# A change to a kernel

A Trainium2 kernel in raw Bass. Each change is traced through the code before it is run; then its result is given, and at the end why.

## The inputs

From the reference program:

~~~python
kernel_name = 'mk_gnn_preln_d2_gnn_r32_5f8c25'
~~~

The reference program's inputs, by name, type and shape:

~~~text
x: float32 [50000, 256]
src: int32 [75000]
dst: int32 [75000]
L0_gnn_W: float32 [3, 256, 256]
L0_gnn_al: float32 [3, 8, 32]
L0_gnn_ar: float32 [3, 8, 32]
L0_gnn_b: float32 [3, 256]
L1_gnn_Wq: float32 [256, 256]
L1_gnn_bq: float32 [256]
L1_gnn_Wk: float32 [256, 256]
L1_gnn_bk: float32 [256]
L1_gnn_Wv: float32 [256, 256]
L1_gnn_bv: float32 [256]
L1_gnn_Wo: float32 [256, 256]
L1_gnn_bo: float32 [256]
~~~

## The kernel

This version passes the check below. Parts that the changes do not touch are left out, as marked.

~~~python
import concourse.bass as bass
from concourse import mybir
from contextlib import ExitStack
F32 = mybir.dt.float32
BF16 = mybir.dt.bfloat16
F16 = mybir.dt.float16
I32 = mybir.dt.int32
ALU = mybir.AluOpType
ACT = mybir.ActivationFunctionType
AX = mybir.AxisListType
N = 50000
E = 75000
F = 256
HEADS = 8
HD = F // HEADS
P = 128
BATCH = 7
NBK = 392
NBATCH = NBK // BATCH
ROW = F + HEADS
T = 588
# ... lines 22 to 24 left out
    def __init__(self, eng, sem, per=0, turn=0, base=0):
        self.eng, self.sem, self.per, self.k = eng, sem, per, 0
# ... lines 27 to 35 left out
class Scope:
# ... lines 37 to 39 left out
    def sb(self, name, shape, dt=F32):
        return self.ctx.enter_context(self.nc.sbuf_tensor(f"{self.tag}_{name}", shape, dt))
    def ps(self, name, shape, dt=F32):
        return self.ctx.enter_context(self.nc.psum_tensor(f"{self.tag}_{name}", shape, dt))
    def sem(self, name):
        self.sems.append(self.ctx.enter_context(self.nc.semaphore(f"{self.tag}_{name}")))
        return self.sems[-1]
# ... lines 47 to 50 left out
                def _(sp):
                    for sem in self.sems:
                        sp.sem_clear(sem)
# ... lines 54 to 57 left out
        block = ctx.enter_context(nc.Block())
        @block.gpsimd
        def _(pool):
            pool.memset(k.ones[:], 1.0).then_inc(filled, 1)
            pool.iota(k.iota_f[:], pattern=[[1, P]], base=0, channel_multiplier=0,
                      allow_small_or_imprecise_dtypes=True).then_inc(filled, 1)
            pool.wait_ge(filled, 2)
            pool.affine_select(out=k.ident[:], in_=k.ones[:], compare_op=ALU.is_equal, fill=0.0,
                               base=0, pattern=[[1, P]], channel_multiplier=-1).then_inc(filled, 1)
            pool.affine_select(out=k.tri_f[:], in_=k.ones[:], compare_op=ALU.is_gt, fill=0.0,
                               base=0, pattern=[[1, P]], channel_multiplier=-1).then_inc(filled, 1)
        @block.vector
        def _(dve):
            dve.wait_ge(filled, 4)
            dve.tensor_copy(k.ones_b[:], k.ones[:]).then_inc(cast, 1)
            dve.wait_ge(cast, 1)
class Constants:
    def __init__(self, s):
        self.pool_dma = [s.sem(f"pool_dma{i}") for i in range(4)]
        self.pool_count = [0] * 4
# ... lines 78 to 82 left out
        self.ones_b = s.sb("ones_b", [P, P], BF16)
NP = NBK * P
# ... lines 85 to 97 left out
        self.last = s.sb(f"last{tag}", [P, NBK])
# ... lines 99 to 108 left out
class Beside:
    def __init__(self, one):
        self.one, self.n, self.due, self.pace = one, 0, 0.0, 0.0
    def more(self, n):
        for _ in range(min(n, NBK - self.n)):
# ... lines 114 to 122 left out
RP = 4
def sort_and_project(nc, k, src, dst, graphs, x, table):
    W = HALO + T
    NG = 2
    BC = 4
    NT = 4 * P + 1
    with ExitStack() as ctx:
# ... lines 130 to 134 left out
        place = s.sb("place", [P, T])
# ... lines 136 to 140 left out
        rows = s.sb("rows", [P, 1])
# ... lines 142 to 154 left out
        before = s.sb("before", [P, NG * 2, NT], BF16)
# ... lines 156 to 169 left out
        xin = s.sb("xin", [P, RP, BATCH, F])
# ... lines 171 to 179 left out
        stats_ready, variances, roots, inverted, scaled, hid, hid_turned, hid_copied, multiplied, taken = (s.sem(n) for n in (
            "stats_ready", "variances", "roots", "inverted", "scaled", "hid", "hid_turned", "hid_copied", "multiplied",
            "taken"))
        x_loaded = [s.sem(f"x_loaded{i}") for i in range(RP)]
        table_stored = [s.sem(f"table_stored{i}") for i in range(2)]
# ... lines 185 to 195 stand in the diff
        @block.sync
        def _(sp):
            sp.wait_ge(cleared, 2)
# ... lines 199 to 208 left out
            def store(a):
                sp.wait_ge(taken, (a.i + 1) * BATCH + 1)
                sp.dma_start(table[bass.ds(a.i * (BATCH * P), BATCH * P), :].rearrange("(b p) f -> p b f", p=P),
                             rows_out[:, a.q]).then_inc(table_stored[a.q], 16)
            def first():
                for h in range(RP):
                    load(Batch(0, h, ring=RP))
            def batch(a, after):
                if after >= RP:
                    load(a.plus(RP))
                store(a)
            turns = NBATCH // RP
# ... lines 221 to 229 left out
            for q in range(2):
                sp.wait_ge(table_stored[q], 16 * (NBATCH // 2))
        @block.gpsimd
        def _(pool):
# ... lines 234 to 245 left out
            pool.memset(both[:], 0.0).then_inc(counted, 1)
            pool.wait_ge(counted, 10)
            pool.wait_ge(sorted_, 1)
# ... lines 249 to 255 stand in the diff
                for i in range(BC):
                    for r in range(2):
                        c = g * BC + i
# ... lines 259 to 271 stand in the diff
                i, b = n // BATCH, n % BATCH
                if b == 0:
                    dve.wait_ge(scaled, i + 1)
                dve.wait_ge(hid_turned, n)
                dve.tensor_scalar(hidden[:, n % RP, :], xin[:, i % RP, b, :], rstd[:, i % RP, b:b + 1], move[:, i % RP, b:b + 1],
                                  ALU.mult, ALU.add).then_inc(hid, 1)
            def statistics(n):
                i, b = n // BATCH, n % BATCH
                if b == 0:
                    dve.wait_ge(x_loaded[i % RP], (i // RP + 1) * 32)
                dve.bn_stats(stats[:, i % RP, b, :], xin[:, i % RP, b, :]).then_inc(stats_ready, 1)
            def variance(i):
                dve.wait_ge(stats_ready, (i + 1) * BATCH + i)
                dve.sem_inc(passed, 1)
# ... lines 286 to 541 left out
        def _(act):
# ... lines 543 to 557 left out
            def first():
                for h in range(2):
                    root(Batch(0, h, ring=RP))
                act.sem_inc(hid_copied, RP - 1)
                rectify(Batch(0, 0, ring=RP), 0)
                act.sem_inc(taken, 1)
            def batch(a, after):
                for b in range(BATCH):
                    ahead(rectify, a, b, 1, after)
                    take(a, b)
                if after >= 2:
                    root(a.plus(2))
# ... lines 570 to 640 left out
def load_weights(nc, k, W, al, ar, b, w_o, b_o):
    L = 3
    with ExitStack() as ctx:
# ... lines 644 to 649 left out
        loaded, chain, moved = s.sem("loaded"), s.sem("chain"), s.sem("moved")
        split = s.sem("split")
        block = ctx.enter_context(nc.Block())
        @block.sync
        def _(sp):
# ... lines 655 to 661 left out
            sp.dma_start(k.b2_row[:], b[2:3].to_broadcast([P, F])).then_inc(loaded, 16)
            sp.dma_start(k.w_o[:], w_o.rearrange("(c p) n -> p c n", p=P)).then_inc(loaded, 16)
            sp.dma_start(rest[:], b_o.rearrange("(o n) -> o n", o=1)).then_inc(loaded, 16)
# ... lines 665 to 671 left out
        def _(dve):
# ... lines 673 to 684 left out
            for j, r in enumerate((rest[:], rest2[:])):
                for i in range(3):
                    ch.link(dve.tensor_copy(part[:, j, i, :], r))
# ... lines 688 to 694 stand in the diff
        block = ctx.enter_context(nc.Block())
        @block.sync
# ... lines 697 to 703 stand in the diff
        v = x[bass.ds(i * (BATCH * P), BATCH * P), :].rearrange("(b p) f -> p b f", p=P)
        sp.dma_start(to[:, 0:a, :], v[:, 0:a, :]).then_inc(loaded, 16)
        sp.dma_start(to[:, a:BATCH, :], v[:, a:BATCH, :]).then_inc(loaded, 16)
    else:
        n0 = (NBATCH - 1) * BATCH * P
        sp.dma_start(to[:, 0:a, :], x[n0:n0 + a * P, :].rearrange("(b p) f -> p b f", p=P)).then_inc(loaded, 16)
        sp.dma_start(to[0:TAIL_REST, a, :], x[n0 + a * P:N, :]).then_inc(loaded, 16)
RG = 4
# ... lines 712 to 714 left out
TURNS = 4
class Batch:
    def __init__(self, turn, h, i=None, ring=RG, size=BATCH):
        self.turn, self.h, self.ring, self.size = turn, h, ring, size
        self.i = turn * ring + h if i is None else i
        self.s, self.q, self.round = h % ring, h % 2, turn + h // ring
        self.pairs = turn * (ring // 2) + h // 2
    def plus(self, d):
        return Batch(self.turn, self.h + d, self.i + d, self.ring, self.size)
    def n(self, b):
        return self.i * self.size + b, (self.h * self.size + b) % 2
def ahead(one, a, b, d, after):
    if b + d < a.size:
        if after >= 0:
            one(a, b + d)
    elif after >= 1:
        one(a.plus(1), b + d - a.size)
def over_batches(eng, first, batch, batches=NBATCH, ring=RG, size=BATCH):
    first()
    looped = batches // ring - 1
    with eng.Fori(0, looped) as turn, eng.register() as number:
        for h in range(ring):
            eng.reg_mov(number, turn * ring + h)
            i = eng.snap(number, min_val=0, max_val=looped * ring - 1)
            batch(Batch(turn, h, i, ring, size), ring)
    left = batches - looped * ring
    for h in range(left):
        batch(Batch(looped, h, ring=ring, size=size), left - 1 - h)
class EdgeSoftmax:
    STEPS = 9
    def __init__(self, nc, k, s, graph, scale):
# ... lines 746 to 760 left out
        self.passed = s.sem("soft_passed")
        self.walled = [s.sem(f"walled{i}") for i in range(RG)]
# ... lines 763 to 827 left out
        last = self.graph.last[:, bass.ds(a.i * BATCH, BATCH)]
        return dve.tensor_tensor(to, self.share[:].rearrange("p (b h) -> p b h", h=HEADS),
                                 last.unsqueeze(2).to_broadcast([P, BATCH, HEADS]), ALU.subtract)
class OneHot:
    def __init__(self, nc, k, s, graph):
        self.nc, self.k, self.graph = nc, k, graph
        self.rows = s.sb("onehot", [P, RG, BATCH, P])
# ... lines 835 to 850 left out
    def copy(self, act, a, g):
        act.wait_ge(self.turned, a.i * 2 + (g + 1))
        n = G0 if g == 0 else BATCH - G0
        self.nc.scalar.copy(self.cols[:, g, 0:n, :].rearrange("p b n -> p (b n)"),
                            self.p_turn[:, 0:n * P]).then_inc(self.copied, 1)
def gat_layer(nc, k, graph, table_in, layer, table_out):
    with ExitStack() as ctx:
        s = Scope(nc, ctx, f"gat{layer}")
        rows = k.rows[:].rearrange("p (s b j c) -> p s b j c", s=RG, b=BATCH, j=2)
        place = s.sb("place", [P, RG, BATCH], I32)
        logit = s.sb("logit", [P, 2, BH])
        mean = s.sb("mean", [P, 2, F])
        mean_t = s.sb("mean_t", [P, TURNS, 2, P])
        out_rows = s.sb("out_rows", [P, 2, BATCH, ROW])
# ... lines 865 to 869 left out
        p_next = [s.ps(f"p_next{i}", [P, 512]) for i in range(2)]
# ... lines 871 to 874 left out
        gathered, before = k.pool_dma[0:RG], k.pool_count[0:RG]
        loaded = [s.sem(f"loaded{i}") for i in range(RG)]
        stored = [s.sem(f"stored{i}") for i in range(2)]
        block = ctx.enter_context(nc.Block())
        turns = NBATCH // RG
        def ring(a, b):
            return (a.h * BATCH + b) % TURNS
        each_er = p_er[:, 0:BATCH * 2 * HEADS].rearrange("p (b c) -> p b c", c=2 * HEADS)
        @block.gpsimd
        def _(pool):
            def gather(a):
                pool.wait_ge(placed, a.i + 1)
                for b in range(BATCH):
                    pool.wait_ge(averaged, a.n(b)[0] + 1)
                    pool.sem_inc(passed, 1)
                    pool.indirect_dma_start(rows[:, a.s, b, 0, :], None, table_in,
                                            bass.IndirectOffsetOnAxis(place[:, a.s, b:b + 1], 0),
                                            bounds_check=N - 1, oob_is_err=False).then_inc(gathered[a.s], 16)
# ... lines 893 to 907 left out
            def first():
                for h in range(RG):
                    soft.load_walls(sp, Batch(0, h))
                for h in range(RG):
                    sp.wait_ge(averaged, (h + 1) * BATCH)
                    load_own(Batch(0, h))
            def batch(a, after):
                if after >= RG:
                    sp.wait_ge(averaged, (a.i + 1) * BATCH + AHEAD)
                    load_own(a.plus(RG))
                    soft.load_walls(sp, a.plus(RG))
                store(a)
# ... lines 920 to 1111 left out
            def finish(a, b):
                n, q = a.n(b)
                act.wait_ge(product, n + TURNS)
                if b == 0:
                    act.wait_ge(stored[a.q], a.pairs * 16)
                nc.scalar.copy(out_rows[:, a.q, b, :], p_next[q][:, 0:ROW])
                nc.scalar.copy(k.er[:, bass.ds(n * (2 * HEADS), 2 * HEADS)], p_next[q][:, ROW:WCOLS]).then_inc(row_done, 1)
# ... lines 1119 to 1145 left out
def last_gat_layer(nc, k, graph, table_in, x, x_out):
    with ExitStack() as ctx:
        s = Scope(nc, ctx, "gat2")
        rows = k.rows[:].rearrange("p (s b j c) -> p s b j c", s=RG, b=BATCH, j=2)
        place = s.sb("place", [P, RG, BATCH], I32)
        logit = s.sb("logit", [P, 2, BH])
        x_rows = s.sb("x_rows", [P, RG, BATCH, F])
# ... lines 1153 to 1160 left out
        gathered, before = k.pool_dma[0:RG], k.pool_count[0:RG]
        loaded = [s.sem(f"loaded{i}") for i in range(RG)]
        x_loaded = [s.sem(f"x_loaded{i}") for i in range(RG)]
        stored = [s.sem(f"stored{i}") for i in range(RG)]
        block = ctx.enter_context(nc.Block())
        turns = NBATCH // RG
# ... lines 1167 to 1171 left out
            def gather(a):
                pool.wait_ge(placed, a.i + 1)
                for b in range(BATCH):
                    pool.wait_ge(averaged, a.n(b)[0] + 1)
                    pool.sem_inc(passed, 1)
                    pool.indirect_dma_start(rows[:, a.s, b, 0, :], None, table_in,
                                            bass.IndirectOffsetOnAxis(place[:, a.s, b:b + 1], 0),
                                            bounds_check=N - 1, oob_is_err=False).then_inc(gathered[a.s], 16)
# ... lines 1180 to 1185 left out
        def _(sp):
# ... lines 1187 to 1197 left out
            def first():
                for h in range(RG):
                    soft.load_walls(sp, Batch(0, h))
                for h in range(RG):
                    load_own(Batch(0, h))
                for h in range(2):
                    load_x(Batch(0, h))
            def batch(a, after):
                if after >= 2:
                    load_x(a.plus(2), after == 2)
                store(a)
                if after >= RG:
                    load_own(a.plus(RG))
                    soft.load_walls(sp, a.plus(RG))
# ... lines 1212 to 1215 left out
        def _(dve):
# ... lines 1217 to 1249 left out
            def first():
# ... lines 1251 to 1274 left out
            def batch(a, after):
# ... lines 1276 to 1311 left out
        def _(pe):
# ... lines 1313 to 1320 left out
            def add_up(a, b):
                n, _ = a.n(b)
                pe.wait_ge(messages, n + 1)
                pe.wait_ge(averaged, n + (AHEAD + 1 - SUMS))
                nc.tensor.matmul(sums(a, b)[:, 0:ROW], hot.rows[:, a.s, b, :], rows[:, a.s, b, 0, :],
                                 start=True, stop=False, skip_group_check=True)
                if b == 0:
                    pe.wait_ge(x_loaded[a.s], (a.round + 1) * 32)
# ... lines 1329 to 1332 left out
            def first():
# ... lines 1334 to 1346 left out
            def batch(a, after):
# ... lines 1348 to 1362 left out
        def _(act):
# ... lines 1364 to 1367 left out
            def first():
                a, then = Batch(0, 0), Batch(0, 1)
                for g in range(2):
                    hot.copy(act, a, g)
                copy_own(a)
                for g in range(2):
                    hot.copy(act, then, g)
                soft.exponentiate(act, a)
                copy_own(then)
                soft.exponentiate(act, then)
            def batch(a, after):
                for b in range(BATCH):
                    if b == 0 and after >= 2:
                        hot.copy(act, a.plus(2), 0)
                    if b == 1 and after >= 2:
                        hot.copy(act, a.plus(2), 1)
                    if b == 2 and after >= 2:
                        copy_own(a.plus(2))
# ... lines 1386 to 1392 stand in the diff
    with ExitStack() as ctx:
        s = Scope(nc, ctx, tag)
        xin = s.sb("xin", [P, RP, BATCH, F])
# ... lines 1396 to 1400 left out
        hidden_t = s.sb("hidden_t", [P, RP, 2, P])
        rows = [s.sb(f"rows{m}", [P, 2, BATCH, part[1]]) for m, part in enumerate(parts)]
# ... lines 1403 to 1408 stand in the diff
                "passed", "chain", "chain_scale", "variances", "roots", "scaled", "hidden_ready",
                "hidden_turned", "copied", "multiplied", "taken"))
        loaded = [s.sem(f"loaded{i}") for i in range(RP)]
        stored = [s.sem(f"stored{i}") for i in range(2)]
        block = ctx.enter_context(nc.Block())
        turns = NBATCH // RP
        HID0, RING0, TAKEN0 = (RP - 1) * BATCH, RP - 1, products - 1
        def batch_of(turn, h):
            return Batch(turn, h, ring=RP)
        def block_of(a, b):
            m = a.h * BATCH + b
            return a.i * BATCH + b, m % RP, m % products
        @block.sync
# ... lines 1422 to 1427 stand in the diff
                if two:
                    sp.wait_ge(own_summed, (a.i + 1) * BATCH)
# ... lines 1430 to 1448 stand in the diff
            eng.wait_ge(multiplied, n)
            to = hidden_t[:, r].rearrange("p c n -> p (c n)")
            if two:
                nc.scalar.copy(to, turned[r][:, 0:F]).then_inc(copied, 1)
            else:
                eng.tensor_copy(to, turned[r][:, 0:F]).then_inc(copied, 1)
        @block.vector
        def _(dve):
            def statistics(a, b):
                if b == 0:
                    dve.wait_ge(loaded[a.s], (a.round + 1) * 32)
                last = dve.bn_stats(stats[:, a.s, b, :], xin[:, a.s, b, :])
                if b == BATCH - 1:
                    ch = Chain(dve, chain, per=2, turn=a.i)
                    ch.link(last)
                    dve.sem_inc(passed, 1)
# ... lines 1465 to 1476 left out
            def take(a, b):
                n, _, r = block_of(a, b)
                dve.wait_ge(multiplied, n + (1 + RING0))
                if b == 0:
                    dve.wait_ge(stored[a.q], a.pairs * (16 * len(parts)))
                for m, (_, _, _, cols, bias) in enumerate(parts):
                    last = dve.tensor_tensor(rows[m][:, a.q, b, 0:cols], product[m][r][:, 0:cols], bias, ALU.add)
                last.then_inc(taken, 1)
            def multiply_own(a, b):
                n, _, _ = block_of(a, b)
                dve.wait_ge(taken, n + (1 + TAKEN0))
# ... lines 1488 to 1493 left out
            def first():
                for h in range(2):
                    for b in range(BATCH):
                        statistics(batch_of(0, h), b)
                scale(batch_of(0, 0))
                if two:
                    dve.sem_inc(taken, TAKEN0)
                else:
                    dve.sem_inc(copied, RING0)
                    copy(dve, batch_of(0, 0), 0)
            def batch(a, after):
# ... lines 1505 to 1518 left out
        def _(act):
# ... lines 1520 to 1529 left out
            def take(a, b):
                n, _, r = block_of(a, b)
                act.wait_ge(multiplied, n + (1 + RING0))
                if b == 0:
                    act.wait_ge(stored[a.q], a.pairs * (16 * len(parts)))
# ... lines 1535 to 1537 left out
                last.then_inc(taken, 1)
            def first():
                act.sem_inc(hid, HID0)
                for h in range(2):
                    root(batch_of(0, h))
                for b in range(3):
                    relu(batch_of(0, 0), b)
                if two:
                    act.sem_inc(copied, RING0)
                    copy(act, batch_of(0, 0), 0)
                else:
                    act.sem_inc(taken, TAKEN0)
            def batch(a, after):
                for b in range(BATCH):
                    ahead(relu, a, b, 3, after)
                    if two:
                        ahead(lambda a, b: copy(act, a, b), a, b, 1, after)
                    else:
                        take(a, b)
                if after >= 2:
                    root(a.plus(2))
            over_batches(act, first, batch, ring=RP)
        @block.tensor
        def _(pe):
# ... lines 1562 to 1568 left out
            def multiply(a, b):
                n, r, out = block_of(a, b)
                pe.wait_ge(copied, n + (1 + RING0))
                pe.wait_ge(taken, n)
# ... lines 1573 to 1577 left out
            def first():
                pe.sem_inc(hid_turned, RING0)
                pe.sem_inc(multiplied, RING0)
                for b in range(2):
                    turn_hidden(batch_of(0, 0), b)
            def batch(a, after):
                for b in range(BATCH):
                    ahead(turn_hidden, a, b, 2, after)
                    multiply(a, b)
# ... lines 1587 to 1589 left out
def dot_layer(nc, k, graph, q_table, kv_table, x_in, x_out):
    KV = 2 * F
    SHARE = F - HEADS
    with ExitStack() as ctx:
        s = Scope(nc, ctx, "dot")
        rows = k.rows[:, 0:RG * BATCH * KV].rearrange("p (s b c) -> p s b c", s=RG, b=BATCH)
# ... lines 1596 to 1601 stand in the diff
        mean_t = s.sb("mean_t", [P, TURNS, 2, P])
        hot = OneHot(nc, k, s, graph)
        soft = EdgeSoftmax(nc, k, s, graph, SCALE)
        p_q = [s.ps(f"p_q{i}", [P, 512]) for i in range(2)]
        p_sum = [s.ps(f"p_sum{i}", [P, 512]) for i in range(2)]
        p_mean = s.ps("p_mean", [P, 512])
        p_next = s.ps("p_next", [P, 512])
        (placed, spread, own_ready, chain_dot, dotted, messages, summed, own_weighed, averaged, mean_turned, mean_copied, product,
# ... lines 1610 to 1615 stand in the diff
        x_loaded = [s.sem(f"x_loaded{i}") for i in range(2)]
        stored = [s.sem(f"stored{i}") for i in range(2)]
        block = ctx.enter_context(nc.Block())
        turns = NBATCH // RG
        def ring(a, b):
# ... lines 1621 to 1637 stand in the diff
        def _(sp):
            def load_own(a):
                sp.dma_start(own_v[:, a.s],
                             kv_table[bass.ds(a.i * (BATCH * P), BATCH * P), F:KV].rearrange("(b p) f -> p b f", p=P)
                             ).then_inc(loaded[a.s], 16)
            def load_q(a):
                sp.dma_start(q_rows[:, a.q], q_table[bass.ds(a.i * (BATCH * P), BATCH * P), :].rearrange(
                    "(b p) f -> p b f", p=P)).then_inc(q_loaded[a.q], 16)
            def load_x(a):
                sp.wait_ge(stored[a.q], a.pairs * 32)
# ... lines 1648 to 1654 stand in the diff
                    sp.dma_start(x_out[n0:n0 + m * P, :].rearrange("(b p) f -> p b f", p=P),
                                 x_rows[:, a.q, 0:m, :]).then_inc(stored[a.q], 16)
                    sp.dma_start(x_out[n0 + m * P:N, :], x_rows[0:TAIL_REST, a.q, m, :]).then_inc(stored[a.q], 16)
                else:
                    v = x_out[bass.ds(a.i * (BATCH * P), BATCH * P), :].rearrange("(b p) f -> p b f", p=P)
                    sp.dma_start(v[:, 0:m, :], x_rows[:, a.q, 0:m, :]).then_inc(stored[a.q], 16)
                    sp.dma_start(v[:, m:BATCH, :], x_rows[:, a.q, m:BATCH, :]).then_inc(stored[a.q], 16)
            def first():
                for h in range(2):
                    load_q(Batch(0, h))
                for h in range(RG):
                    soft.load_walls(sp, Batch(0, h))
                for h in range(RG):
                    load_own(Batch(0, h))
                load_x(Batch(0, 0))
                for h in range(2):
                    sp.wait_ge(spread, (h + 1) * BATCH + 1)
                    load_q(Batch(0, h + 2))
            def batch(a, after):
                if after >= 1:
                    load_x(a.plus(1))
                if after >= RG:
                    sp.wait_ge(spread, (a.i + 3) * BATCH + 1)
                    load_q(a.plus(RG))
                    sp.wait_ge(averaged, (a.i + 1) * BATCH + AHEAD)
                    load_own(a.plus(RG))
                    soft.load_walls(sp, a.plus(RG))
                store(a, after == 0)
            over_batches(sp, first, batch)
            for q in range(2):
                sp.wait_ge(stored[q], 32 * (NBATCH // 2))
        @block.vector
        def _(dve):
            def make_place(a):
                dve.wait_ge(gathered[a.s], a.round * (16 * BATCH) + before[a.s])
                dve.tensor_copy(place[:, a.s, :], graph.index[:, bass.ds(a.i * BATCH, BATCH)]).then_inc(placed, 1)
            def multiply_q(a, b):
                n, q = a.n(b)
                if b == 0:
                    dve.wait_ge(gathered[a.s], (a.round + 1) * (16 * BATCH) + before[a.s])
# ... lines 1695 to 1703 left out
            def weigh(a, b):
                v = rows[:, a.s, b, F:KV].rearrange("p (h d) -> p h d", h=HEADS)
                w = soft.weight[:, a.q, b * HEADS:(b + 1) * HEADS]
                dve.tensor_tensor(v, v, w.unsqueeze(2).to_broadcast([P, HEADS, HD]), ALU.mult).then_inc(messages, 1)
            def weigh_own(a, b):
                n, q = a.n(b)
                if b == 0:
                    dve.wait_ge(loaded[a.s], (a.round + 1) * 16)
                dve.wait_ge(summed, n + 1)
                v = own_v[:, a.s, b, :].rearrange("p (h d) -> p h d", h=HEADS)
                dve.scalar_tensor_tensor(out=v, in0=p_sum[q][:, 0:HEADS].unsqueeze(2).to_broadcast([P, HEADS, HD]),
                                         scalar=1.0, in1=v, op0=ALU.add, op1=ALU.mult).then_inc(own_weighed, 1)
            def average(a, b):
                n, q = a.n(b)
                dve.wait_ge(own_weighed, n + 1)
# ... lines 1719 to 1731 stand in the diff
                for h in range(RG):
                    make_place(Batch(0, h))
                for h in range(RG):
                    hot.make(dve, Batch(0, h))
# ... lines 1736 to 1760 left out
            def batch(a, after):
                for b in range(BATCH):
# ... lines 1763 to 1786 left out
                    ahead(weigh_own, a, b, 3, after)
                    if b == 1 and after >= RG:
                        make_place(a.plus(RG))
                    ahead(sum_heads, a.plus(2), b, 4, after - 2)
# ... lines 1791 to 1797 stand in the diff
            def spread_q(a, b):
                n, q = a.n(b)
# ... lines 1800 to 1803 left out
                if b == 0:
                    pe.wait_ge(q_loaded[a.q], (a.pairs + 1) * 16)
                nc.tensor.matmul(p_q[q][:, 0:QROW], hot.cols[:, g, b - g * G0, :], q_rows[:, a.q, b, :],
                                 start=True, stop=True).then_inc(spread, 1)
            def add_up(a, b):
                n, q = a.n(b)
                pe.wait_ge(messages, n + 1)
                pe.wait_ge(averaged, n + (AHEAD - 1))
                nc.tensor.matmul(p_sum[q][:, 0:QROW], hot.rows[:, a.s, b, :], rows[:, a.s, b, SHARE:KV],
                                 start=True, stop=True).then_inc(summed, 1)
            def turn_mean(a, b):
                n, q = a.n(b)
                pe.wait_ge(averaged, n + (AHEAD + 1))
                pe.wait_ge(mean_copied, n)
                for c in range(2):
                    last = nc.tensor.transpose(p_mean[:, c * P:(c + 1) * P], mean[:, q, c * P:(c + 1) * P], k.ident[:])
                last.then_inc(mean_turned, 1)
# ... lines 1821 to 1831 stand in the diff
                pe.sem_inc(spread, 1)
                a, then, last = (Batch(0, h) for h in range(3))
# ... lines 1834 to 1854 left out
            def batch(a, after):
# ... lines 1856 to 1870 left out
        def _(act):
            def copy_own(a, b):
                n, q = a.n(b)
                act.wait_ge(spread, n + 2)
                nc.scalar.copy(own[:, a.q, b * HEADS:(b + 1) * HEADS], p_q[q][:, F:QROW]).then_inc(own_ready, 1)
            def copy_mean(a, b):
                n, q = a.n(b)
# ... lines 1878 to 1883 stand in the diff
                for g in range(2):
                    hot.copy(act, a, g)
# ... lines 1886 to 1897 left out
                for g in range(2):
                    hot.copy(act, last, g)
                for b in range(5):
                    copy_own(last, b)
# ... lines 1902 to 1907 stand in the diff
                        hot.copy(act, a.plus(3), 1)
                    if b == 6 and after >= 2:
                        soft.exponentiate(act, a.plus(2))
                    ahead(copy_mean, a, b, 2, after)
            over_batches(act, first, batch)
STATE = ROW + HEADS
def any_degrees_layer(nc, k, tag, keys, others, table, side, finish, scale=None):
    dot = scale is not None
    cols, side_cols, at = (2 * F, QROW, F) if dot else (ROW, HEADS, 0)
    state = nc.dram_tensor(f"{tag}_state", (NP, STATE), F32, kind="Internal").ap()
    with ExitStack() as ctx:
# ... lines 1919 to 1925 left out
        rows = s.sb("rows", [P, cols])
# ... lines 1927 to 1942 left out
        (loaded, cleared, emptied, chain, asked, diag_ready, key_spread, logits, logits_spread, maxima, powered,
         messages, summed, updated, passed) = (s.sem(n) for n in (
             "loaded", "cleared", "emptied", "chain", "asked", "diag_ready", "key_spread", "logits",
             "logits_spread", "maxima", "powered", "messages", "summed", "updated", "passed"))
        arrived, before = k.pool_dma, list(k.pool_count)
        block = ctx.enter_context(nc.Block())
        full, rest = E // T, E % T
        @block.sync
        def _(sp):
            sp.wait_ge(cleared, 1)
            for to, of in ((key_i, keys), (oth_i, others)):
                for lo, hi in ((0, 112), (112, full)):
                    sp.dma_start(to[lo:hi, :], of[lo * T:hi * T].rearrange("(p t) -> p t", t=T)).then_inc(loaded, 16)
                sp.dma_start(to[full:full + 1, 0:rest],
                             of[full * T:E].rearrange("(p t) -> p t", p=1)).then_inc(loaded, 16)
            for i in range(NBATCH):
                sp.dma_start(state[i * BATCH * P:(i + 1) * BATCH * P, :].rearrange("(b p) c -> p b c", p=P),
                             empty[:]).then_inc(emptied, 16)
            sp.wait_ge(emptied, 16 * NBATCH)
        @block.gpsimd
        def _(pool):
            pool.wait_ge(emptied, 16 * NBATCH)
            with pool.Fori(0, T) as t:
                pool.wait_ge(arrived[3], t * 16 + before[3])
                pool.wait_ge(asked, t + 1)
                pool.sem_inc(passed, 1)
                for i, (to, of, c, bound) in enumerate(((old, state, 0, NP), (rows, table, 1, N), (mine, side, 0, NP))):
                    pool.indirect_dma_start(to[:], None, of, bass.IndirectOffsetOnAxis(ask[:, c:c + 1], 0),
                                            bounds_check=bound - 1, oob_is_err=False).then_inc(arrived[i], 16)
                pool.wait_ge(updated, t + 1)
                pool.sem_inc(passed, 1)
                pool.indirect_dma_start(state, bass.IndirectOffsetOnAxis(ask[:, 2:3], 0), new[:], None,
                                        bounds_check=NP - 1, oob_is_err=False).then_inc(arrived[3], 16)
# ... lines 1976 to 2054 left out
        def _(act):
            with act.Fori(0, T) as t:
                act.wait_ge(maxima, t + 1)
                nc.scalar.activation(powers[:], diffs[:, 0], ACT.Exp)
                nc.scalar.activation(message[:, 0:HEADS], diffs[:, 1], ACT.Exp).then_inc(powered, 1)
# ... lines 2060 to 2064 left out
        block = ctx.enter_context(nc.Block())
        @block.sync
        def _(sp):
            sp.dma_start(er_table.rearrange("(b p) h -> p b h", p=P),
                         k.er[:].rearrange("p (b h) -> p b h", h=2 * HEADS)[:, :, 0:HEADS]).then_inc(written, 16)
            sp.wait_ge(written, 16)
def finish_nodes(nc, k, tag, state, kind, layer=0, table_out=None, x_in=None, x_out=None):
    with ExitStack() as ctx:
# ... lines 2073 to 2076 left out
        mean_t = s.sb("mean_t", [P, 2, P])
# ... lines 2078 to 2080 left out
        p_next = s.ps("p_next", [P, 512])
        loaded, x_loaded, x_cleared, chain, divided, turned, copied, product, made, stored = (s.sem(n) for n in (
            "loaded", "x_loaded", "x_cleared", "chain", "divided", "turned", "copied", "product", "made", "stored"))
        block = ctx.enter_context(nc.Block())
# ... lines 2085 to 2117 left out
        def _(dve):
            dve.memset(x_row[:], 0.0).then_inc(x_cleared, 1)
            PER = {"table": 3, "sum": 4, "product": 3}[kind]
            def one(b, have):
# ... lines 2122 to 2140 left out
                if kind == "product":
                    dve.wait_ge(product, b + 1)
                    dve.tensor_tensor(out_row[:, 0:F], p_next[:, 0:F], x_row[:], ALU.add).then_inc(made, 1)
# ... lines 2144 to 2146 left out
        def _(pe):
            def one(b, have):
# ... lines 2149 to 2161 left out
                last.then_inc(product, 1)
# ... lines 2163 to 2165 left out
        def _(act):
            def one(b, have):
                if kind == "table":
# ... lines 2169 to 2173 left out
                    act.wait_ge(product, b + 1)
                    nc.scalar.copy(out_row[:], p_next[:, 0:ROW])
                    nc.scalar.copy(k.er[:, bass.ds(b * (2 * HEADS), 2 * HEADS)], p_next[:, ROW:WCOLS]).then_inc(made, 1)
                else:
                    act.wait_ge(turned, b + 1)
                    nc.scalar.copy(mean_t[:].rearrange("p c n -> p (c n)"), p_mean[:, 0:F]).then_inc(copied, 1)
# ... lines 2180 to 2182 left out
def gnn_kernel(nc, x, src, dst, W, al, ar, b, w_qkv, b_qkv, w_o, b_o, out):
    with ExitStack() as ctx:
# ... lines 2185 to 2189 left out
        k.w_o = s.sb("w_o", [P, 2, F])
        k.bias_parts = s.sb("bias_parts", [3, F], BF16)
        k.b2_parts = s.sb("b2_parts", [3, F], BF16)
        k.er = s.sb("er", [P, NBK * 2 * HEADS])
        by_dst, by_src = (Graph(s, lambda name, shape: nc.dram_tensor(name, shape, F32, kind="Internal").ap(), g)
# ... lines 2195 to 2200 stand in the diff
        make_constants(nc, k)
        load_weights(nc, k, W, al, ar, b, w_o, b_o)
        sort_and_project(nc, k, src, dst, (by_dst, by_src), x, tables[0])
        k.rows = s.sb("rows", [P, RG * BATCH * 2 * ROW])
        crowded = nc.values_load(k.crowded[0:1, 0:1].bitcast(mybir.dt.uint32), min_val=0, max_val=1)
        dealt = list(k.pool_count)
# ... lines 2207 to 2210 left out
        if_fit, k.pool_count = k.pool_count, dealt
        with nc.Else():
            for layer in range(3):
                write_er(nc, k, layer, er_table)
                kind = "sum" if layer == 2 else "table"
                any_degrees_layer(nc, k, f"any{layer}", dst, src, tables[layer % 2], er_table,
                                  lambda state: finish_nodes(nc, k, f"end{layer}", state, kind, layer,
                                                             tables[(layer + 1) % 2], x, x2))
# ... lines 2219 to 2230 stand in the diff
                              lambda state: finish_nodes(nc, k, "end3", state, "product", x_in=x2, x_out=out), SCALE)
def kernel(x, src, dst, L0_gnn_W, L0_gnn_al, L0_gnn_ar, L0_gnn_b, L1_gnn_Wq, L1_gnn_bq, L1_gnn_Wk, L1_gnn_bk,
# ... lines 2233 to 2239 left out
    w_qkv = np.concatenate([head_major(np.asarray(w).T) for w in (L1_gnn_Wq, L1_gnn_Wk, L1_gnn_Wv)], axis=1)
    b_qkv = np.concatenate([head_major(b) for b in (L1_gnn_bq, L1_gnn_bk, L1_gnn_bv)])
# ... lines 2242 to 2254 left out
~~~

## The check

Each version is built for the chip and then run in the instruction-level simulator with its race detector on. The run must end, and the outputs must be finite and agree with the reference within bounds. A version can fail by a data race, a semaphore race, a deadlock, NaN or inf, wrong values, a read of memory that it has not written, or a refusal by the build. The simulator fills memory that was never written with NaN and refuses most reads of bytes that still belong to an earlier tile.

## Change 1, to the kernel above

~~~diff
--- before.py
+++ after.py
@@ -185,11 +185,11 @@
         there_at, back_at, dealt_at, count_at, flags_at = {}, {}, {}, [], []
         loaded, cleared, counted, chain = (s.sem(n) for n in ("loaded", "cleared", "counted", "chain"))
         ready_there, there, ready_back, back = (s.sem(n) for n in ("ready_there", "there", "ready_back", "back"))
-        compared, rows_found, listed, asked, passed = (s.sem(n) for n in (
-            "compared", "rows_found", "listed", "asked", "passed"))
-        sorted_, dealt, dealt_turned, dealt_taken, flagged, flags_summed, walled, stored = (s.sem(n) for n in (
-            "sorted", "dealt", "dealt_turned", "dealt_taken", "flagged", "flags_summed", "walled", "stored"))
-        fetched, fetched_before = k.pool_dma[0], k.pool_count[0]
+        compared, rows_found, asked, passed = (s.sem(n) for n in ("compared", "rows_found", "asked", "passed"))
+        sorted_, dealt, dealt_turned, dealt_taken, flagged, flags_summed, walled = (s.sem(n) for n in (
+            "sorted", "dealt", "dealt_turned", "dealt_taken", "flagged", "flags_summed", "walled"))
+        fetched, listed, stored = k.pool_dma[0:3]
+        fetched_before, listed_before, stored_before = k.pool_count[0:3]
         block = ctx.enter_context(nc.Block())
         full, rest = E // T, E % T
         blocks = [(i * P, P) for i in range(NBK // P)] + [(NBK // P * P, NBK % P)]
@@ -249,7 +249,7 @@
             for g, graph in enumerate(graphs):
                 pool.dma_start(graph.edges[0:2 * P, :].rearrange("(p r) c -> p (r c)", r=2), pair[0][:, g, :]).then_inc(listed, 16)
                 pool.dma_start(graph.edges[2 * P:2 * P + 2, :], none[0:2, 0:P]).then_inc(listed, 16)
-            pool.wait_ge(listed, 64)
+            pool.wait_ge(listed, listed_before + 64)
             pool.wait_ge(asked, 1)
             pool.sem_inc(passed, 1)
             for g, graph in enumerate(graphs):
@@ -259,13 +259,14 @@
                         pool.indirect_dma_start(window[:, c, r * P:(r + 1) * P], None, graph.edges,
                                                 bass.IndirectOffsetOnAxis(ask[:, r, c:c + 1], 0),
                                                 bounds_check=2 * P + 1, oob_is_err=False).then_inc(fetched, 16)
-            k.pool_count[0] += 16 * NG * BC * 2
+            for i, n in enumerate((16 * NG * BC * 2, 64, 64)):
+                k.pool_count[i] += n
             pool.wait_ge(walled, 1)
             for g, graph in enumerate(graphs):
                 pool.dma_start(graph.walls[0:3 * P, :].rearrange("(i p) c -> p i c", p=P),
                                both[:, g, 0:3, 0:WALL]).then_inc(stored, 16)
                 pool.dma_start(graph.walls[3 * P:NBK, :], both[0:NBK - 3 * P, g, 3, 0:WALL]).then_inc(stored, 16)
-            pool.wait_ge(stored, 64)
+            pool.wait_ge(stored, stored_before + 64)
         @block.vector
         def _(dve):
             def normalise(n):
@@ -688,7 +689,7 @@
                     if i < 2:
                         ch.link(dve.tensor_tensor(r, r, part[:, j, i, :], ALU.subtract))
             dve.sem_inc(split, 1)
-def load_qkv(nc, k, w_qkv, b_qkv):
+def load_qkv(nc, k, w_qkv, b_qkv, b_o):
     with ExitStack() as ctx:
         s = Scope(nc, ctx, "weights_qkv")
         loaded = s.sem("loaded")
@@ -697,7 +698,8 @@
         def _(sp):
             sp.dma_start(k.w_qkv[:], w_qkv.rearrange("(c p) n -> p c n", p=P)).then_inc(loaded, 16)
             sp.dma_start(k.b_qkv_row[:], b_qkv.rearrange("(o n) -> o n", o=1).to_broadcast([P, 3 * F])).then_inc(loaded, 16)
-            sp.wait_ge(loaded, 32)
+            sp.dma_start(k.b_o_row[:], b_o.rearrange("(o n) -> o n", o=1).to_broadcast([P, F])).then_inc(loaded, 16)
+            sp.wait_ge(loaded, 48)
 def load_nodes(sp, x, to, i, loaded, last):
     a = TAIL_FULL
     if not last:
@@ -1386,7 +1388,7 @@
                     if b == 6 and after >= 2:
                         soft.exponentiate(act, a.plus(2))
             over_batches(act, first, batch)
-def project(nc, k, tag, x, parts, er=None):
+def project(nc, k, tag, x, parts, more, x_more, er=None):
     padded = x.shape[0] == NP
     two = len(parts) > 1
     products = 2 if two else RP
@@ -1403,6 +1405,9 @@
         turned = [s.ps(f"turned{i}", [P, 512]) for i in range(RP)]
         product = [[s.ps(f"product{m}{i}", [P, 512]) for i in range(products)] for m in range(len(parts))]
         own = s.sb("own", [P, F])
+        x_rows = k.rows[:, 0:2 * BATCH * F].rearrange("p (q b f) -> p q b f", q=2, b=BATCH)
+        added = s.sem("added")
+        more_stored = [s.sem(f"more_stored{i}") for i in range(2)]
         (own_product, own_summed, passed, chain, chain_scale, variances, roots, scaled, hid, hid_turned, copied, multiplied, taken) = (
             s.sem(n) for n in (
                 "own_product", "own_summed",
@@ -1422,6 +1427,8 @@
         def _(sp):
             def load(a, last=False):
                 sp.wait_ge(hid, a.i * BATCH)
+                sp.sem_inc(passed, 1)
+                sp.wait_ge(added, a.i + 1)
                 load_nodes(sp, x, xin[:, a.s], a.i, loaded[a.s], last and not padded)
             def store(a):
                 sp.wait_ge(taken, (a.i + 1) * BATCH + TAKEN0)
@@ -1430,19 +1437,37 @@
                 for m, part in enumerate(parts):
                     sp.dma_start(part[0][bass.ds(a.i * (BATCH * P), BATCH * P), :].rearrange("(b p) f -> p b f", p=P),
                                  rows[m][:, a.q]).then_inc(stored[a.q], 16)
+            def store_more(a):
+                sp.wait_ge(added, a.i + (RP + 1))
+                sp.dma_start(x_more[bass.ds(a.i * (BATCH * P), BATCH * P), :].rearrange("(b p) f -> p b f", p=P),
+                             x_rows[:, a.q]).then_inc(more_stored[a.q], 16)
             for h in range(RP):
                 load(batch_of(0, h))
             with sp.Fori(0, turns - 2) as turn:
                 for h in range(RP):
                     load(batch_of(turn, h + RP))
+                    store_more(batch_of(turn, h))
                     store(batch_of(turn, h))
             for h in range(2 * RP):
                 a = batch_of(turns - 2, h)
                 if h < RP:
                     load(a.plus(RP), h == RP - 1)
+                store_more(a)
                 store(a)
             for q in range(2):
+                sp.wait_ge(more_stored[q], 16 * (NBATCH // 2))
                 sp.wait_ge(stored[q], 16 * (NBATCH // 2) * len(parts))
+        @block.gpsimd
+        def _(pool):
+            def add_more(a):
+                pool.wait_ge(loaded[a.s], (a.round + 1) * 32)
+                pool.wait_ge(more_stored[a.q], a.pairs * 16)
+                pool.tensor_tensor(x_rows[:, a.q], xin[:, a.s], more.unsqueeze(1).to_broadcast([P, BATCH, F]),
+                                   ALU.add).then_inc(added, 1)
+            pool.sem_inc(added, RP)
+            with pool.Fori(0, turns) as turn:
+                for h in range(RP):
+                    add_more(batch_of(turn, h))
         def copy(eng, a, b):
             n, r, _ = block_of(a, b)
             eng.wait_ge(hid_turned, n + (1 + RING0))
@@ -1596,6 +1621,7 @@
         own_v = s.sb("own_v", [P, RG, BATCH, F])
         q_rows = s.sb("q_rows", [P, 2, BATCH, QROW])
         x_rows = s.sb("x_rows", [P, 2, BATCH, F])
+        out_rows = s.sb("out_rows", [P, TURNS, F])
         place = s.sb("place", [P, RG, BATCH], I32)
         own = s.sb("own_logit", [P, 2, BH])
         mean = s.sb("mean", [P, 2, F])
@@ -1610,6 +1636,7 @@
          row_done, passed) = (s.sem(n) for n in (
              "placed", "spread", "own_ready", "chain_dot", "dotted", "messages", "summed", "own_weighed", "averaged",
              "mean_turned", "mean_copied", "product", "row_done", "passed"))
+        taken = s.sem("taken")
         gathered, before = k.pool_dma[0:RG], k.pool_count[0:RG]
         loaded = [s.sem(f"loaded{i}") for i in range(RG)]
         q_loaded = [s.sem(f"q_loaded{i}") for i in range(2)]
@@ -1621,17 +1648,31 @@
             return (a.h * BATCH + b) % TURNS
         @block.gpsimd
         def _(pool):
-            def gather(a):
-                pool.wait_ge(placed, a.i + 1)
+            def gather(a, b):
+                if b == 0:
+                    pool.wait_ge(placed, a.i + 1)
+                pool.wait_ge(averaged, a.n(b)[0] + 1)
+                pool.sem_inc(passed, 1)
+                pool.indirect_dma_start(rows[:, a.s, b, 0:KV], None, kv_table,
+                                        bass.IndirectOffsetOnAxis(place[:, a.s, b:b + 1], 0),
+                                        bounds_check=N - 1, oob_is_err=False).then_inc(gathered[a.s], 16)
+            def finish(a, b):
+                if b == 0:
+                    pool.wait_ge(x_loaded[a.q], (a.pairs + 1) * 16)
+                pool.wait_ge(taken, a.n(b)[0] + 1)
+                v = x_rows[:, a.q, b, :]
+                pool.tensor_tensor(v, v, out_rows[:, ring(a, b), :], ALU.add).then_inc(row_done, 1)
+            def first():
+                for h in range(RG):
+                    for b in range(BATCH):
+                        gather(Batch(0, h), b)
+            def batch(a, after):
                 for b in range(BATCH):
-                    pool.wait_ge(averaged, a.n(b)[0] + 1)
-                    pool.sem_inc(passed, 1)
-                    pool.indirect_dma_start(rows[:, a.s, b, 0:KV], None, kv_table,
-                                            bass.IndirectOffsetOnAxis(place[:, a.s, b:b + 1], 0),
-                                            bounds_check=N - 1, oob_is_err=False).then_inc(gathered[a.s], 16)
-            with pool.Fori(0, turns) as turn:
-                for h in range(RG):
-                    gather(Batch(turn, h))
+                    finish(a, b)
+                    if after >= RG:
+                        gather(a.plus(RG), b)
+            pool.sem_inc(row_done, TURNS - 1)
+            over_batches(pool, first, batch)
             for h in range(RG):
                 k.pool_count[h] += turns * 16 * BATCH
         @block.sync
@@ -1648,7 +1689,7 @@
                 sp.dma_start(x_rows[:, a.q], x_in[bass.ds(a.i * (BATCH * P), BATCH * P), :].rearrange(
                     "(b p) f -> p b f", p=P)).then_inc(x_loaded[a.q], 16)
             def store(a, last=False):
-                sp.wait_ge(row_done, (a.i + 1) * BATCH)
+                sp.wait_ge(row_done, (a.i + 1) * BATCH + (TURNS - 1))
                 m = TAIL_FULL
                 if last:
                     n0 = (NBATCH - 1) * BATCH * P
@@ -1719,13 +1760,6 @@
                 dve.wait_ge(mean_turned, n)
                 dve.tensor_tensor(mean[:, q], p_sum[q][:, HEADS:QROW], own_v[:, a.s, b, :],
                                   ALU.add).then_inc(averaged, 1)
-            def finish(a, b):
-                n, q = a.n(b)
-                dve.wait_ge(product, n + TURNS)
-                if b == 0:
-                    dve.wait_ge(x_loaded[a.q], (a.pairs + 1) * 16)
-                v = x_rows[:, a.q, b, :]
-                dve.tensor_tensor(v, p_next[:, 0:F], v, ALU.add).then_inc(row_done, 1)
             def first():
                 dve.sem_inc(averaged, AHEAD)
                 dve.sem_inc(chain_dot, 1)
@@ -1791,7 +1825,6 @@
                     if b == 4 and after >= RG:
                         hot.make(dve, a.plus(RG))
                     ahead(average, a, b, 3, after)
-                    finish(a, b)
             over_batches(dve, first, batch)
         @block.tensor
         def _(pe):
@@ -1821,11 +1854,11 @@
             def multiply(a, b):
                 n, q = a.n(b)
                 pe.wait_ge(mean_copied, n + 1)
-                pe.wait_ge(row_done, n)
+                pe.wait_ge(taken, n)
                 for c in range(2):
-                    nc.tensor.matmul(p_next[:, 0:F], mean_t[:, ring(a, b), c, :], k.w_o[:, c, :], start=(c == 0), stop=False)
-                nc.tensor.matmul(p_next[:, 0:F], k.ones_b[0:3, :], k.bias_parts[:],
-                                 start=False, stop=True).then_inc(product, 1)
+                    last = nc.tensor.matmul(p_next[:, 0:F], mean_t[:, ring(a, b), c, :], k.w_o[:, c, :],
+                                            start=(c == 0), stop=(c == 1))
+                last.then_inc(product, 1)
             def first():
                 pe.sem_inc(mean_turned, 1)
                 pe.sem_inc(product, TURNS - 1)
@@ -1878,6 +1911,11 @@
                 act.wait_ge(mean_turned, n + 2)
                 act.wait_ge(product, n)
                 nc.scalar.copy(mean_t[:, ring(a, b)].rearrange("p c n -> p (c n)"), p_mean[:, 0:F]).then_inc(mean_copied, 1)
+            def finish(a, b):
+                n, _ = a.n(b)
+                act.wait_ge(product, n + TURNS)
+                act.wait_ge(row_done, n)
+                nc.scalar.copy(out_rows[:, ring(a, b), :], p_next[:, 0:F]).then_inc(taken, 1)
             def first():
                 act.sem_inc(own_ready, 1)
                 a, then, last = (Batch(0, h) for h in range(3))
@@ -1902,6 +1940,7 @@
             def batch(a, after):
                 for b in range(BATCH):
                     ahead(copy_own, a.plus(2), b, 5, after - 2)
+                    finish(a, b)
                     if b == 0 and after >= 3:
                         hot.copy(act, a.plus(3), 0)
                     if b == 3 and after >= 3:
@@ -2195,6 +2234,7 @@
                           for g in range(2))
         tables = [nc.dram_tensor(f"table{i}", (NP, ROW), F32, kind="Internal").ap() for i in range(2)]
         x2 = nc.dram_tensor("x2", (NP, F), F32, kind="Internal").ap()
+        x2_more = nc.dram_tensor("x2_more", (NP, F), F32, kind="Internal").ap()
         er_table = nc.dram_tensor("er_table", (NP, HEADS), F32, kind="Internal").ap()
         q_table = nc.dram_tensor("q_table", (NP, QROW), F32, kind="Internal").ap()
         kv_table = nc.dram_tensor("kv_table", (NP, 2 * F), F32, kind="Internal").ap()
@@ -2219,12 +2259,14 @@
         with ExitStack() as late:
             k.w_qkv = late.enter_context(nc.sbuf_tensor("w_qkv", [P, 2, 3 * F], F32))
             k.b_qkv_row = late.enter_context(nc.sbuf_tensor("b_qkv_row", [P, 3 * F], F32))
-            load_qkv(nc, k, w_qkv, b_qkv)
+            k.b_o_row = late.enter_context(nc.sbuf_tensor("b_o_row", [P, F], F32))
+            load_qkv(nc, k, w_qkv, b_qkv, b_o)
             project(nc, k, "qkv", x2, [(q_table, QROW, k.w_qkv[:, :, 0:F], F, k.b_qkv_row[:, 0:F]),
-                                       (kv_table, 2 * F, k.w_qkv[:, :, F:3 * F], 2 * F, k.b_qkv_row[:, F:3 * F])])
+                                       (kv_table, 2 * F, k.w_qkv[:, :, F:3 * F], 2 * F, k.b_qkv_row[:, F:3 * F])],
+                    k.b_o_row[:], x2_more)
         if_crowded, k.pool_count = k.pool_count, if_fit
         with nc.If(crowded == FITS):
-            dot_layer(nc, k, by_src, q_table, kv_table, x2, out)
+            dot_layer(nc, k, by_src, q_table, kv_table, x2_more, out)
         k.pool_count = if_crowded
         with nc.Else():
             any_degrees_layer(nc, k, "any3", src, dst, kv_table, q_table,
~~~

### Trace

1. The diff, hunk by hunk.
- `sort_and_project`: `listed` and `stored` become `k.pool_dma[1]` and `[2]`, with base counts; `k.pool_count[0:3]` grows by 128, 64, 64; the two waits of 64 are rebased.
- `load_qkv`: a third load, into `k.b_o_row`; the wait becomes 48.
- `project`: arguments `more, x_more`; `x_rows` as a view of `k.rows`; semaphores `added`, `more_stored`; `load` also waits on `added`; `store_more`; a Pool block with `add_more`.
- `dot_layer`: `out_rows` (4 slots) and `taken`; the Pool queue mixes `gather(a, b)` with `finish(a, b)`; `store` waits 3 higher; DVE's `finish` goes; PE `multiply` waits on `taken` and drops the bias matmul; ACT gains `finish`.
- `gnn_kernel`: DRAM `x2_more`, SBUF `b_o_row`, new call arguments.

2. Sort counts. Per graph there are two `listed` DMAs, so 2·2·16 = 64; the same holds for `stored`. `stored_before` is captured before `k.pool_count[i] += n`, so the later wait targets the old base + 64. `dealt = list(k.pool_count)` is taken after the sort, and the later layers read `before` from the counts. Both branches therefore start from the right base. The printed waits on both names are rebased; waits in lines 286 to 541 are not visible.

3. Does the `added` handshake in `project` hold? Pool starts with `pool.sem_inc(added, RP)`, giving 4. Loads 0 to 3 need 1 to 4 and start. Load 4 needs 5, which is `add_more(0)`, the reader of slot 0. Load 30 needs 31 = 4 + 27, so batch 26 in slot 2 has been read. Load 55 needs 56, so batch 51. `store_more(a)` waits `a.i + 5`, exactly `add_more(a.i)`. Closed.

4. `add_more` waits `loaded[a.s] >= (a.round + 1) * 32`; each load raises 32, and the next load of that semaphore is held by `added`, so no foreign increment can meet the wait. `more_stored[a.q]` waits `a.pairs * 16`: batch 2 waits 16 (batch 0 stored), batch 55 waits 27·16. The final 28·16 matches 56/2 stores. The SP order is load(i+4), store_more(i), store(i); `add_more(i)` needs store_more(i-2), issued earlier. No cycle.

5. Could ACT overwrite `xin` while Pool reads it? The tile that relu writes is in omitted lines. But `load` refills `xin` after `hid` and `added`, without waiting for PE's transposes, which fits relu writing elsewhere. Pool and relu then both only read. The printed `bn_stats` also only reads.

6. `x_rows` takes 2·7·256 = 3584 of the 4·7·2·264 = 14784 elements of `k.rows`. The GAT blocks using it are over, and `project` ends after every `more_stored`, so later gathers cannot meet these reads. Out-of-range indices in the dot layer leave old row contents; those are now partly x2 plus bias, as finite as before. The Pool operands are all SBUF fp32 of shape [P,7,256], a legal elementwise add; the Trainium skill's GPSIMD reference lists elementwise work as slow there rather than forbidden, and bars PSUM.

7. `b_o_row`: three DMAs, 48, waited in full before `project`. `x2_more` has NP rows; 56 batches of 896 rows are 50176 = NP, so every row that `load_x` reads is written. The fast path now gives x2 + b_o + product, so dropping the `bias_parts` matmul there loses nothing. The crowded path still reads x2, with its own product code untouched here.

8. The dot output chain. Product starts at 3; multiply(n) brings it to n+4; ACT waits `product, n + TURNS`. `taken` becomes n+1; PE multiply(n+1) waits n+1 before writing `p_next` again. So the PE write and the ACT read of that bank are ordered. Matmul flags are start at c=0 and stop at c=1, with `then_inc` on the last.

9. `out_rows` reuse: `row_done` starts at 3, and ACT waits `row_done, n`. n=0..3 pass on the seed; n=4 needs one Pool finish, slot 0; n=28 needs 25 finishes, so block 24 in slot 0 is read. Ring indices stay aligned since 28 % 4 = 0. SP's store waits (i+1)·7 + 3, all seven adds.

10. `x_rows` in dot: Pool waits x_loaded (pairs+1)·16 at b=0, then adds in place. `load_x(a+1)` needs only store(a-1), and SP issues it before its long waits in batch a. Pool touches different data in neighbouring instructions, so the skill's warning that the Q7 cores are not mutually ordered does not bite.

11. Does Pool's mixed order lock up? `over_batches` gives 13 turns with `after = 4`: `first` gathers batches 0 to 3, the loop 4 to 55, the tail none; that agrees with `turns * 16 * BATCH`. `gather(a+4, 0)` stands behind `finish(a, 0)` and waits for `make_place(a+4)` at DVE step (a,1). DVE no longer waits on `product`, and ACT's `row_done` wait leaves slack of four blocks. Gather(n+28) needs averaged n+29; `first` gathers 28 blocks on the seed, so AHEAD is at least 28 and the wait needs at most average(n). Average(n) comes earlier on DVE. No cycle is seen.

12. Does ACT's `finish(n)` block something PE needs first? copy_mean(n) is issued in step n-2, ahead of finish(n), so multiply(n) has its input. The hot copies and copy_mean(n+2) stand behind finish(n). A PE order with turn_mean(n+3) before multiply(n) would need copy_mean(n+2) and lock. PE's batch body is left out; ACT's distance of 2 fits a PE distance of 2, in which case turn_mean(n+2) needs only copy_mean(n+1). Open, but nothing printed shows the bad order.

13. What did DVE's removed waits order? `hot.make(a+4)` at b=4 overwrites `hot.rows` of batch a; average(a,6) at b=3 already waited through `own_weighed` on `summed`, hence on add_up(a,6). Gathers wait on `averaged`. PE's former `row_done` edge brought DVE up to average(n+2), which turn_mean(n+2) waits for itself. Nothing printed depended on more.

14. Space: dot grows by 4096 bytes for `out_rows`, `project` by 1024 for `b_o_row`; the total cannot be formed, as several tiles are unseen. No PSUM is added.

15. Weighing: every visible count closes. The riskiest access is ACT's read of `p_next` against the next multiply, closed by `pe.wait_ge(taken, n)`. What remains is the unseen PE order and SBUF headroom. The forecast is a pass.

Verdict before the run: it passes the check (chance of passing: 80 in 100).

### Result

The version passed the check. It also gave the right result on a Trainium2 chip.

## Why change 1 passed

A near version failed with a data race:

~~~text
RaceCondition: Single-core race (core 0)
WRITE(qkv_xin) without proper synchronization with prior op READ(qkv_xin) which is Pool instruction #1220, but this WRITE is only synchronized with Pool instructions through #1219. The current op is SDMA packets on HWDGE queue of SP (qSPDynamicHW) engines 0,1,2,3,4,5,6,7,8,9,10,11,12,13,14,15 (#823 on engine 0).
Prior Instruction I-19314 :  PL TensorTensor wait:S[qkv_more_stored0]>=R[Pool_tmp_19311] out=[dt.float32@kept_rows_set:[[14784, 128], [1, 1792]]] in=[dt.float32@qkv_xin_set:[[7168, 128], [1, 1792]], dt.float32@b_o_row_set:[[256, 128], [0, 7], [1, 256]]] op=AluOpType.add  update:S[qkv_added]++1
[cut]
~~~

From that version to this one:

~~~diff
--- before.py
+++ after.py
@@ -1428,5 +1428,6 @@
             def load(a, last=False):
                 sp.wait_ge(hid, a.i * BATCH)
-                sp.wait_ge(added, a.i)
+                sp.sem_inc(passed, 1)
+                sp.wait_ge(added, a.i + 1)
                 load_nodes(sp, x, xin[:, a.s], a.i, loaded[a.s], last and not padded)
             def store(a):
@@ -1666,10 +1667,9 @@
                     for b in range(BATCH):
                         gather(Batch(0, h), b)
-                for b in range(2):
-                    gather(Batch(0, RG), b)
             def batch(a, after):
                 for b in range(BATCH):
-                    ahead(gather, a.plus(RG), b, 2, after - RG)
                     finish(a, b)
+                    if after >= RG:
+                        gather(a.plus(RG), b)
             pool.sem_inc(row_done, TURNS - 1)
             over_batches(pool, first, batch)
~~~

The tightest place is the refill of `xin` in `project`, because Pool's `add_more` is a new reader of each slot. `pool.sem_inc(added, RP)` seeds 4, and each add raises one more. The add of batch j therefore brings `added` to j + 5. `load` for batch i overwrites the slot of batch i - 4, whose add brings the count to i + 1, which is exactly what `sp.wait_ge(added, a.i + 1)` asks. Loads 0 to 3 pass on the seed.

The near version waited `sp.wait_ge(added, a.i)`. For batch 4 that is met by the seed alone, before batch 0 has been added; in general it covers only the add of batch i - 5. The message says this: the DMA write to `qkv_xin` is synchronized with Pool through #1219, while the reader is #1220, the TensorTensor that updates `S[qkv_added]++1`. It is one add short.

The rule is the code's count: a DMA refill must wait for the last read of that slot by each other engine. The added `sp.sem_inc(passed, 1)` stands between the two waits and changes no count of `added`; what it alone does is not run. The near version also issued Pool's dot-layer gathers two blocks ahead; its message names only the `xin` pair, so that order's effect is not shown.

The trace in hindsight. The forecast was right. Step 3 decided it: load 4 needs 5, load 30 needs 31 = 4 + 27, load 55 needs 56, each the add of the batch four earlier. The recount agrees.

One false step: 1, "`k.pool_count[0:3]` grows by 128, 64, 64". With `NG = 2` and `BC = 4`, the first term `16 * NG * BC * 2` is 256, which is also what the 16 gathers on `fetched` add at 16 each. The diff leaves that term as it was, so the slip does not change the verdict.

Step 5 rested on the left-out relu, step 12 on PE's left-out batch body, step 11 on `AHEAD`, whose value is not printed, and step 14 on unseen tiles. The pass settles for the simulator that the order does not lock, and the build that space suffices; the separate chip run gave the right result.

To carry over. When a change adds a reader on another engine to a ring that DMA refills, compute for one refill the exact semaphore value that the slot's last read produces, seed included, and compare it with the wait; one less leaves that last read uncovered.
